# A change to a kernel

A Trainium2 kernel in Tile for eight cores. Each change is traced through the code before it is run; then its result is given, and at the end why.

## The inputs

From the reference program:

~~~python
kernel_name = 'mk_flamingo_gated_d1_seqx_r8_4a287d'
~~~

The reference program's inputs, by name, type and shape, before any split over the cores:

~~~text
x: bfloat16 [8, 128, 256]
ctx_2048: bfloat16 [8, 128, 256]
g_xattn: bfloat16 [1]
g_ffn: bfloat16 [1]
L0_xattn_ssm_kernel: bfloat16 [16, 256]
L0_xattn_D: bfloat16 [16]
L0_ffn_gating_w: bfloat16 [256, 8]
L0_ffn_w1: bfloat16 [8, 256, 1024]
L0_ffn_b1: bfloat16 [8, 1024]
L0_ffn_w2: bfloat16 [8, 1024, 256]
L0_ffn_b2: bfloat16 [8, 256]
~~~

## The kernel

This version passes the check below.

~~~python
from contextlib import ExitStack
import numpy as np
import ml_dtypes
from concourse import mybir
import concourse.bass as bass
BF = mybir.dt.bfloat16
F16 = mybir.dt.float16
F32 = mybir.dt.float32
U32 = mybir.dt.uint32
ALU = mybir.AluOpType
ACT = mybir.ActivationFunctionType
ALL = ("core_a", "core_b", "hbm")
CAP = 320
NT = 384
def input_shard_spec():
    return {
        "x": (None, ALL, None),
        "ctx_2048": (None, ALL, None),
        "L0_xattn_ssm_kernel": (ALL, None),
        "L0_xattn_D": (ALL,),
        "L0_ffn_w1": (ALL, None, None),
        "L0_ffn_b1": (ALL, None),
        "L0_ffn_w2": (ALL, None, None),
        "L0_ffn_b2": (ALL, None),
    }
def _consts():
    p = np.arange(128)
    return -(p[:, None] >= p[None, :]).astype(np.float32).astype(ml_dtypes.bfloat16)
def _consts16():
    iota = np.broadcast_to(np.arange(1, NT + 1, dtype=np.float32), (128, NT))
    eye = np.eye(128, dtype=np.float32)
    return np.concatenate([eye, iota], axis=1).astype(np.float16)
def _consts32():
    p = np.arange(128, dtype=np.float32)
    last = p % (CAP - 256) + 257
    cols = [p + 1, p + 129, last] + [np.full(128, i, np.float32) for i in range(8)]
    return np.stack(cols, axis=1).astype(np.float32)
def kernel(tc, ins, outs):
    with tc.manual_schedule():
        _body(tc, ins, outs)
def _body(tc, ins, outs):
    nc = tc.nc
    x, ctx = ins["x"], ins["ctx_2048"]
    kern, Dp = ins["L0_xattn_ssm_kernel"], ins["L0_xattn_D"]
    gw, w1, b1, w2, b2 = (ins["L0_ffn_" + k] for k in ("gating_w", "w1", "b1", "w2", "b2"))
    g1, g2 = ins["g_xattn"], ins["g_ffn"]
    out = outs[0]
    G = [list(range(8))]
    V, S, P, PE, SP = nc.vector, nc.scalar, nc.gpsimd, nc.tensor, nc.sync
    cbf = nc.inline_tensor(_consts(), name="cbf")
    c16 = nc.inline_tensor(_consts16(), name="c16")
    c32 = nc.inline_tensor(_consts32(), name="c32")
    with ExitStack() as es:
        sb = es.enter_context(tc.sbuf_pool(name="sb", bufs=1))
        ps = es.enter_context(tc.psum_pool(name="ps", bufs=1))
        def st(shape, dt, name):
            return sb.tile(shape, dt, name=name)
        def pw(shape, dt, name):
            return ps.tile(shape, dt, name=name, tag="w", bufs=4)
        def pz(shape, dt, name, tag):
            return pw(shape, dt, name) if tag == "w" else ps.tile(shape, dt, name=name, tag=tag)
        xs, cs = st([128, 256], BF, "xs"), st([128, 256], BF, "cs")
        ds = st([128, 2], BF, "ds")
        DI = st([128, 2, 128], BF, "DI")
        gs = st([128, 2], BF, "gs")
        K = st([128, 128], BF, "K")
        K16 = st([128, 128 + NT], F16, "K16")
        K32 = st([128, 11], F32, "K32")
        Wg = st([128, 2, 8], F16, "Wg")
        Th = [st([128, 256], BF, f"Th{h}") for h in range(2)]
        kp = st([2, 384], BF, "kp")
        gt = st([128, 2, 8], BF, "gt")
        W1 = st([128, 2, 1024], BF, "W1")
        W1c = st([128, 2, 1024], BF, "W1c")
        cmb = st([128, 1024], BF, "cmb")
        TD = st([128, 2, 128], BF, "TD")
        W2 = st([128, 8, 256], BF, "W2")
        b1r = st([8, 128], BF, "b1r")
        b2b = st([128, 256], BF, "b2b")
        ones = st([128, 128], BF, "ones")
        I = st([128, 128], BF, "I")
        eps = st([128, 1], F32, "eps")
        mean1 = st([128, 128], BF, "mean1")
        hT = st([128, 8, CAP], BF, "hT")
        dum = ps.tile([128, 512], F32, name="dum", tag="dum")
        wm = st([128, 512], BF, "wm")
        def warm(n, cols=512):
            for _ in range(n):
                PE.matmul(dum[:, 0:cols], wm[:, 0:128], wm[:, 0:cols], start=True, stop=True)
        V.memset(kp[:, 0:128], 0.0)
        V.memset(wm[:], 0.0)
        V.memset(ones[:], 1.0)
        S.preload_act_table_set("natural_log_exp_and_others")
        P.dma_start(out=xs[:], in_=x[:, :, :].rearrange("b c l -> (b c) l"))
        P.dma_start(out=gs[:, 0:1], in_=g1[:].rearrange("(o h) -> o h", o=1).broadcast_to([128, 1]))
        SP.dma_start(out=kp[:, 128:384], in_=kern[:, :])
        SP.dma_start(out=cs[:], in_=ctx[:, :, :].rearrange("b c l -> (b c) l"))
        SP.dma_start(out=ds[:], in_=Dp[:].rearrange("(o h) -> o h", o=1).broadcast_to([128, 2]))
        SP.dma_start(out=gt[:], in_=gw[:, :].rearrange("(k p) e -> p k e", p=128))
        P.affine_select(I[:], ones[:], pattern=[[-1, 128]], compare_op=ALU.is_equal, fill=0.0, base=0, channel_multiplier=1)
        for h in range(2):
            row = kp[h : h + 1, :]
            src = bass.AP(tensor=row.tensor, offset=row.offset + 128, ap=[list(row.ap[0]), [-1, 128], [1, 256]])
            SP.dma_start(out=Th[h][:], in_=src)
        TA, TB = ([t[:, k * 128 : k * 128 + 128] for t in Th] for k in range(2))
        SP.dma_start(out=W1[:], in_=w1[0, :, :].rearrange("(k p) h -> p k h", p=128))
        SP.dma_start(out=K32[:], in_=c32[:, :])
        SP.dma_start(out=K[:], in_=cbf[:, :])
        SP.dma_start(out=K16[:], in_=c16[:, :])
        SP.dma_start(out=gs[:, 1:2], in_=g2[:].rearrange("(o h) -> o h", o=1).broadcast_to([128, 1]))
        V.memset(eps[:], 1e-5)
        V.memset(mean1[:], -1.0 / 256.0)
        gf = st([128, 2], F32, "gf")
        tg = st([128, 2], F32, "tg")
        oT = st([128, 2, 128], BF, "oT")
        def gate(k):
            g = slice(k, k + 1)
            V.tensor_scalar(gf[:, g], gs[:, g], 30.0, 2.0, ALU.min, ALU.mult)
            S.activation(gf[:, g], gf[:, g], ACT.Exp)
            yield
            yield V.tensor_scalar(gf[:, g], gf[:, g], 1.0, -0.5, ALU.add, ALU.mult)
            yield V.reciprocal(gf[:, g], gf[:, g])
            yield V.tensor_scalar(tg[:, g], gf[:, g], 1.0, None, ALU.add)
        bst = st([128, 6], F32, "bst")
        mv = st([128, 2], F32, "mv")
        rs = st([128, 1], F32, "rs")
        q = st([128, 256], BF, "q")
        cT = st([128, 2, 128], BF, "cT")
        xT = st([128, 2, 128], BF, "xT")
        qT = st([128, 2, 128], BF, "qT")
        def transposes(src_t):
            pt = pw([128, 2, 128], BF, "pt")
            for k in range(2):
                PE.transpose(pt[:, k, :], src_t[:, k * 128 : (k + 1) * 128], I[:])
            return pt
        warm(4)
        V.bn_stats(bst[:], xs[:])
        V.bn_aggr(mv[:], bst[:])
        mr = st([128, 8, 2], BF, "mr")
        xr = st([128, 8, 256], BF, "xr")
        nrr = st([128, 8, 1], F32, "nrr")
        wr = st([128, 8, 1], F32, "wr")
        PIECES = [(6, 2), (5, 1), (4, 1), (3, 1), (2, 1), (1, 1), (0, 1)]
        NP = len(PIECES)
        sd = [st([128, 8, 32 * n], BF, f"sd{k}") for k, (_, n) in enumerate(PIECES)]
        rv = [st([128, 8, 32 * n], BF, f"rv{k}") for k, (_, n) in enumerate(PIECES)]
        fw = [st([128, 2, 256], BF, f"fw{k}") for k in range(4)]
        fa = [fw[b0 // 2][:, b0 % 2 : b0 % 2 + n, :] for b0, n in PIECES]
        fo = [st([128, 32 * n], BF, f"fo{k}") for k, (_, n) in enumerate(PIECES)]
        xo = [st([128, 32 * n], BF, f"xo{k}") for k, (_, n) in enumerate(PIECES)]
        outs_all = [mr[:], xr[:], nrr[:], wr[:]] + [t[:] for t in rv + fw]
        cc = es.enter_context(tc.collective(replica_groups=G, shared_outs=outs_all, sems=10 + NP))
        P.tensor_tensor(
            DI[:], I[:].unsqueeze(1).broadcast_to([128, 2, 128]), ds[:].unsqueeze(2).broadcast_to([128, 2, 128]), ALU.mult
        )
        def unmix(dst, pt):
            S.copy(dst[:].rearrange("p m (c b) -> p m c b", b=8), pt[:].rearrange("p m (b c) -> p m c b", b=8))
        unmix(cT, transposes(cs))
        gate0 = gate(0)
        S.activation(rs[:], mv[:, 1:2], ACT.Ln, bias=1e-5)
        next(gate0)
        S.activation(rs[:], rs[:], ACT.Exp, scale=-0.5)
        ptx = transposes(xs)
        warm(3)
        kv = [[st([128, 8, 8, 8], BF, f"kv{m}{h}") for h in range(2)] for m in range(2)]
        cTv = cT[:].rearrange("p m (h i b) -> p m h i b", h=2, b=8)
        def mkkv(m, h, eng):
            a = cTv[:, m, h].unsqueeze(2).broadcast_to([128, 8, 8, 8])
            bq = cTv[:, m, h].unsqueeze(1).broadcast_to([128, 8, 8, 8])
            eng.tensor_tensor(kv[m][h][:], a, bq, ALU.mult)
        mkkv(0, 0, V)
        next(gate0)
        V.tensor_scalar(q[:], xs[:], mv[:, 0:1], rs[:], ALU.subtract, ALU.mult)
        next(gate0)
        V.tensor_tensor(TD[:, 0], TA[0], DI[:, 0, :], ALU.add)
        next(gate0)
        mkkv(1, 1, P)
        mkkv(0, 1, V)
        mkkv(1, 0, P)
        unmix(xT, ptx)
        V.tensor_tensor(TD[:, 1], TA[1], DI[:, 1, :], ALU.add)
        qTv = qT[:].rearrange("p m (h i b) -> p m h i b", h=2, b=8)
        Pm = [st([128, 8, 2, 8, 8], BF, f"Pm{l}") for l in range(2)]
        ysb = [[st([128, 8, 8, 8], BF, f"ysb{l}{h}") for h in range(2)] for l in range(2)]
        own = {(0, 0): 4, (0, 1): 2, (1, 1): 2, (1, 0): 4}
        ytag = {(0, 0): ("x20", "x21"), (0, 1): ("w", "w"), (1, 1): ("w", "w"), (1, 0): ("dum", "w")}
        def rows(l, h, g):
            return slice(0, own[l, h]) if g == 0 else slice(own[l, h], 8)
        def kvf(m, h, r):
            return kv[m][h][:, r].rearrange("p i j b -> p (i j b)")
        def ytiles(l, h):
            y = {g: pz([128, (own[l, h], 8 - own[l, h])[g], 8, 8], F32, f"y{g}", ytag[l, h][g]) for g in (1, 0)}
            return [y[0], y[1]]
        def terms(l, h):
            return [(TD[:, h], 1), (TB[h], 0)] if l else [(TD[:, h], 0)]
        def conv(l, h):
            y = ytiles(l, h)
            todo = terms(l, h)
            for k, (a, m) in enumerate(todo):
                for g in range(2):
                    b = kvf(m, h, rows(l, h, g))
                    PE.matmul(y[g][:].rearrange("p i j b -> p (i j b)"), a, b, start=(k == 0), stop=(k == len(todo) - 1))
            return y
        def via_act(l, h, y):
            S.copy(ysb[l][h][:, rows(l, h, 1)], y[1][:])
        def qmul(l, h, g, y):
            r = rows(l, h, g)
            src = y[0][:] if g == 0 else ysb[l][h][:, r]
            qq = qTv[:, l, h, r].unsqueeze(2).broadcast_to([128, r.stop - r.start, 8, 8])
            V.tensor_tensor(Pm[l][:, r, h], src, qq, ALU.mult)
        cm = dum[:, 0:8]
        PE.matmul(cm[:], mean1[:], gt[:, 0, :], start=True, stop=False)
        PE.matmul(cm[:], mean1[:], gt[:, 1, :], start=False, stop=True)
        ncs = st([128, 8], F32, "ncs")
        ptq = transposes(q)
        for m in range(2):
            S.mul(
                qT[:, m, :].rearrange("p (c b) -> p c b", b=8), ptq[:, m, :].rearrange("p (b c) -> p c b", b=8), tg[:, 0:1]
            )
        S.copy(ncs[:], cm[:])
        y00, y01, y11 = conv(0, 0), conv(0, 1), conv(1, 1)
        qmul(0, 0, 0, y00)
        via_act(0, 0, y00)
        qmul(0, 1, 0, y01)
        P.tensor_tensor(Wg[:], gt[:], ncs[:].unsqueeze(1).broadcast_to([128, 2, 8]), ALU.add)
        P.dma_start(out=b1r[:], in_=b1[0, :].rearrange("(k p) -> k p", p=128))
        P.dma_start(out=b2b[:], in_=b2[0:1, :].broadcast_to([128, 256]))
        qmul(0, 0, 1, y00)
        via_act(0, 1, y01)
        qmul(1, 1, 0, y11)
        qmul(0, 1, 1, y01)
        via_act(1, 1, y11)
        y10 = conv(1, 0)
        x2 = [ps.tile([128, 128], F32, name=f"x2{k}", tag=f"x2{k}") for k in range(2)]
        lg = ps.tile([128, 8], F32, name="lg", tag="lg")
        for l in range(2):
            PE.matmul(x2[l][:], xT[:, l, :], I[:], start=True, stop=False)
            PE.matmul(lg[:], xT[:, l, :], Wg[:, l, :], start=(l == 0), stop=False)
        qmul(1, 0, 0, y10)
        qmul(1, 1, 1, y11)
        via_act(1, 0, y10)
        qmul(1, 0, 1, y10)
        xb = st([128, 256], BF, "xb")
        def lhs(l, i):
            return Pm[l][:, i].rearrange("p h j b -> p (h j b)")
        def project(l, steps):
            for what, i in steps:
                if what:
                    PE.matmul(x2[l][:], lhs(l, i), I[:], start=False, stop=(i == 7))
                else:
                    PE.matmul(lg[:], lhs(l, i), Wg[:, l, :], start=False, stop=(l == 1 and i == 7))
        project(0, [(1, i) for i in range(8)] + [(0, i) for i in range(8)])
        S.copy(xb[:, 0:128], x2[0][:])
        project(1, [(w, i) for r in (range(2), range(2, 4), range(4, 8)) for w in (0, 1) for i in r])
        cw = []
        for k in range(2):
            c = pw([128, 512], F32, "cw")
            for j in range(2):
                PE.matmul(c[:], mean1[:], W1[:, j, k * 512 : k * 512 + 512], start=(j == 0), stop=(j == 1))
            cw.append(c)
        bst2 = st([128, 2, 6], F32, "bst2")
        mv2 = st([128, 2], F32, "mv2")
        rs2 = st([128, 1], F32, "rs2")
        mx = st([128, 8], F32, "mx")
        ix = st([128, 8], U32, "ix")
        eq = st([128, 8, 2], BF, "eq")
        mk = st([128, 8], F32, "mk")
        io8 = K32[:, 3:11]
        oe = st([128, 3, 256], BF, "oe")
        V.bn_stats(bst2[:, 0, :], xb[:, 0:128])
        V.max(mx[:], lg[:])
        V.max_index(ix[:], mx[:], lg[:])
        V.bn_stats(bst2[:, 1, :], x2[1][:])
        V.tensor_tensor(
            eq[:],
            io8.unsqueeze(2).broadcast_to([128, 8, 2]),
            ix[:, 0:2].unsqueeze(1).broadcast_to([128, 8, 2]),
            ALU.is_equal,
        )
        V.bn_aggr(mv2[:], bst2[:])
        V.tensor_tensor(mk[:], eq[:, :, 0], eq[:, :, 1], ALU.add)
        S.activation(rs2[:], mv2[:, 1:2], ACT.Ln, bias=1e-5)
        S.activation(rs2[:], rs2[:], ACT.Exp, scale=-0.5)
        S.copy(xb[:, 128:256], x2[1][:])
        S.copy(cmb[:, 0:512], cw[0][:])
        S.copy(cmb[:, 512:1024], cw[1][:])
        S.copy(W2[0:1, 0, 0:1], cmb[0:1, 1023:1024])
        SP.dma_start(out=W2[:], in_=w2[0, :, :].rearrange("(k p) d -> p k d", p=128))
        def center(c, eng):
            cc_ = slice(256 * c, 256 * c + 256)
            eng.tensor_tensor(W1c[:, :, cc_], W1[:, :, cc_], cmb[:, cc_].unsqueeze(1).broadcast_to([128, 2, 256]), ALU.add)
        nb = st([128, 1], F32, "nb")
        E = st([128, 8], F32, "E")
        Sm = st([128, 1], F32, "Sm")
        E2 = st([128, 8], F32, "E2")
        den = st([128, 1], F32, "den")
        wt = st([128, 8, 1], F32, "wt")
        def weights():
            yield V.tensor_tensor(E2[:], E[:], mk[:], ALU.mult)
            yield V.reduce_sum(den[:], E2[:], axis=mybir.AxisListType.X)
            yield V.scalar_tensor_tensor(den[:], Sm[:], 1e-8, den[:], ALU.mult, ALU.add)
            yield V.reciprocal(den[:], den[:])
            yield V.tensor_scalar(wt[:, :, 0], E2[:], den[:], tg[:, 1:2], ALU.mult, ALU.mult)
        a2a, ag = "R p S f -> S p R f", "R p f -> S p R f"
        tok = "R (c b) S f -> S (R c) b f"
        def send(k, dst, src, **kw):
            return cc.remote_dma_broadcast_einops(dst[:], src[:], remote_sem=cc.sems[k], **kw)
        def sendf(k, dst, src, **kw):
            d = dst[:].rearrange("p b l -> p (b l)").rearrange("p (s f) -> p s f", s=8)
            return cc.remote_dma_broadcast_einops(d, src[:], remote_sem=cc.sems[k], local_sem=cc.sems[9 + NP], **kw)
        def recv(k, dst, n):
            cc.wait_inc(cc.sems[k], n, acquire=[dst[:]])
        xrv = xr[:].rearrange("p b (h f) -> p h b f", h=2)
        def sendx(h):
            return cc.remote_dma_broadcast_einops(
                xrv[:, h], xb[:, h * 128 : h * 128 + 128], remote_sem=cc.sems[1 + 3 * h], repeat="R (c b) f -> S (R c) b f", sizes={"b": 8}
            )
        n1 = sendx(0)
        n0 = send(0, mr, eq, rearrange=tok, sizes={"b": 8})
        n2 = send(2, nrr, rs2, repeat="R (c b) f -> S (R c) b f", sizes={"b": 8})
        n4 = sendx(1)
        recv(0, mr, n0)
        I16, IO = K16[:, 0:128], K16[:, 128 : 128 + NT]
        incb = st([128, 8], BF, "incb")
        pe16 = st([128, 8], F16, "pe16")
        pos = st([128, 8], F32, "pos")
        ms = st([128, 8], F32, "ms")
        b1T = st([128, 8], F32, "b1T")
        posB = st([128, 1024], F16, "posB")
        pp = pw([128, 8], F32, "pp")
        V.tensor_tensor_scan(incb[:], mr[:, :, 0], mr[:, :, 1], 0.0, ALU.add, ALU.add)
        for k in range(2):
            PE.matmul(pp[:], K[:], mr[:, :, k], start=(k == 0), stop=False)
        PE.matmul(pp[:], ones[:], incb[:], start=False, stop=True)
        b1p = pw([128, 8], BF, "b1p")
        PE.transpose(b1p[:], b1r[:], I[0:8, 0:8])
        b2T = st([128, 2], F32, "b2T")
        b2p = pz([128, 2], F32, "b2p", "dum")
        for k in range(2):
            PE.matmul(b2p[:, k : k + 1], b2b[0:1, k * 128 : k * 128 + 128], ones[0:1, 0:1], start=True, stop=True)
        V.tensor_tensor(ms[:], mr[:, :, 0], mr[:, :, 1], ALU.add)
        V.scalar_tensor_tensor(pos[:], pp[:], 1.0, ms[:], ALU.add, ALU.mult)
        V.scalar_tensor_tensor(pe16[:], pp[:], 1.0, ms[:], ALU.add, ALU.mult)
        def spread(hh):
            pr = ps.tile([128, 512], F32, name="pr", tag=f"x2{hh}")
            for r in range(4):
                rr = hh * 4 + r
                PE.matmul(pr[:, r * 128 : (r + 1) * 128], pe16[:, rr : rr + 1].broadcast_to([128, 128]), I16, start=True, stop=True)
            return pr
        S.copy(posB[:, 0:512], spread(0)[:])
        for c in range(4):
            center(c, P)
        cc.wait_inc(cc.sems[1], n1, acquire=[xrv[:, 0]])
        recv(2, nrr, n2)
        cc.wait_inc(cc.sems[4], n4, acquire=[xrv[:, 1]])
        wid = [min(CAP, 128 * b + 128) for b in range(8)]
        Dt = [st([128, wid[b]], BF, f"D{b}") for b in range(8)]
        pb = [pw([128, CAP], F32, f"pb{k}") for k in range(2)]
        wsteps = weights()
        order = [7, 6, 5, 4, 3, 2, 0, 1]
        for j, b in enumerate(order):
            V.tensor_scalar(Dt[b][:], IO[:, 0 : wid[b]], pos[:, b : b + 1], nrr[:, b, :], ALU.is_equal, ALU.mult)
        V.tensor_scalar(nb[:], mx[:, 0:1], rs2[:], -1.0, ALU.mult, ALU.mult)
        V.tensor_copy(b1T[:], b1p[:])
        gate1 = gate(1)
        next(gate1)
        def disp(j, k):
            b = order[j]
            PE.matmul(
                pb[k][:, 0 : wid[b]], xr[:, b, k * 128 : (k + 1) * 128], Dt[b][:], start=(j == 0), stop=(j == 7)
            )
        for k in range(2):
            disp(0, k)
            disp(1, k)
        for j in (2, 3):
            for k in range(2):
                disp(j, k)
        for k in range(2):
            for j in range(4, 8):
                disp(j, k)
        S.activation(E[:], lg[:], ACT.Exp, bias=nb[:], scale=rs2[:], accum_out=Sm[:])
        bT = st([128, 2, CAP], BF, "bT")
        V.tensor_copy(bT[:, 0, :], pb[0][:])
        S.copy(bT[:, 1, :], pb[1][:])
        pid = P.partition_id()
        xrf = xr[:].rearrange("p b l -> p (b l)")
        for k, (b0, n) in enumerate(PIECES):
            P.tensor_copy(xo[k][:], xrf[:, bass.ds(pid * (32 * n) + b0 * 256, 32 * n)])
        CT = st([128, 3, 1024], BF, "CT")
        posB1 = spread(1)
        S.copy(b2T[:], b2p[:])
        S.copy(posB[:, 512:1024], posB1[:])
        def chosen(k):
            V.tensor_scalar(CT[:, k, 128 * k :], posB[:, 128 * k :], K32[:, k : k + 1], None, ALU.is_equal)
        for _ in gate1:
            pass
        hps = {}
        def ffn1(m, k):
            if m not in hps:
                hps[m] = pz([128, CAP], F32, "hp", ("lg", "w", "w", "x20", "x21", "w", "w", "lg")[m])
            PE.matmul(hps[m][:], W1c[:, k, m * 128 : (m + 1) * 128], bT[:, k, :], start=(k == 0), stop=(k == 1))
        def relu(m):
            if m % 2 == 0:
                S.activation(hT[:, m, :], hps[m][:], ACT.Relu, bias=b1T[:, m : m + 1])
            else:
                V.tensor_scalar(hT[:, m, :], hps[m][:], b1T[:, m : m + 1], 0.0, ALU.add, ALU.max)
        for m in range(4):
            ffn1(m, 0)
        for m in range(4):
            ffn1(m, 1)
            relu(m)
        for m in range(4, 8):
            ffn1(m, 0)
            ffn1(m, 1)
            relu(m)
        next(wsteps)
        chosen(0)
        next(wsteps)
        chosen(2)
        next(wsteps)
        chosen(1)
        for _ in wsteps:
            pass
        n3 = send(3, wr, wt, rearrange=tok, sizes={"b": 8})
        recv(3, wr, n3)
        def ffn2(s, ms=range(8), op=None):
            if op is None:
                op = pz([128, 256], F32, "op", ("w", "x21")[s])
            for m in ms:
                PE.matmul(op[:], hT[:, m, s * 128 : (s + 1) * 128], W2[:, m, :], start=(m == 0), stop=(m == 7))
            if ms[-1] == 7:
                V.tensor_tensor(oe[:, s, :], op[:], b2b[:], ALU.add)
            return op
        ffn2(0)
        for d in range(2):
            opT = pz([128, 64], F32, "opT", ("w", "x20")[d])
            for m in range(8):
                PE.matmul(opT[:], W2[:, m, d * 128 : d * 128 + 128], hT[:, m, 256:320], start=(m == 0), stop=(m == 7))
            both = oT[:, d, :].rearrange("p (o f) -> p o f", o=2)
            S.activation(both, opT[:].unsqueeze(1).broadcast_to([128, 2, 64]), ACT.Identity, bias=b2T[:, d : d + 1])
        oq = pz([128, 2, 128], BF, "oq", "dum")
        op1 = ffn2(1, range(0, 5))
        for d in range(2):
            PE.transpose(oq[:, d, :], oT[:, d, :], I[:])
        ffn2(1, range(5, 8), op1)
        S.copy(oe[:, 2, :], oq[:].rearrange("p d f -> p (d f)"))
        cps = {}
        def comb(b, ss):
            use = [s for s in ((0, 2, 1) if b > 5 else (2, 0, 1)) if s <= b]
            if b not in cps:
                cps[b] = pz([128, 256], F32, "cp", ("x21", "dum", "x20", "w", "w", "lg", "w", "w")[b])
            for s in ss:
                if s in use:
                    k = slice(64 * (b % 2), 64 * (b % 2) + 64) if s == 2 else slice(0, 128)
                    PE.matmul(
                        cps[b][:], CT[k, s, b * 128 : (b + 1) * 128], oe[k, s, :], start=(s == use[0]), stop=(s == use[-1])
                    )
        def scale(b):
            k = [i for i, (b0, n) in enumerate(PIECES) if b0 <= b < b0 + n][0]
            j = (b - PIECES[k][0]) * 256
            o = sd[k][:].rearrange("p s f -> p (s f)")[:, j : j + 256]
            if b % 2 == 0:
                S.mul(o, cps[b][:], wr[:, b, :])
            else:
                V.tensor_scalar(o, cps[b][:], wr[:, b, :], None, ALU.mult)
        def total(k):
            fp = pz([128, 32 * PIECES[k][1]], F32, "fp", "w")
            for r in range(8):
                PE.matmul(fp[:], I[:], rv[k][:, r, :], start=(r == 0), stop=(r == 7))
            V.tensor_tensor(fo[k][:], fp[:], xo[k][:], ALU.add)
        def out_piece(k):
            total(k)
            return sendf(5 + NP + PIECES[k][0] // 2, fa[k], fo[k], repeat=ag)
        def give(k):
            n = send(5 + k, rv[k], sd[k], rearrange=a2a, local_sem=cc.sems[9 + NP])
            recv(5 + k, rv[k], n)
        comb(7, [0])
        comb(6, [0])
        for b in range(7, 1, -1):
            comb(b, [2])
        last = [b0 for b0, _ in PIECES]
        for b in range(7, -1, -1):
            comb(b, [1] if b > 5 else [0, 1])
            scale(b)
            if b in last:
                give(last.index(b))
        incs = [0] * 4
        for k, (b0, n) in enumerate(PIECES):
            incs[b0 // 2] += out_piece(k)
            if b0 % 2 == 0:
                recv(5 + NP + b0 // 2, fw[b0 // 2], incs[b0 // 2])
        linc = nc.gpsimd.remote_dma_broadcast_local_sem_inc
        cc.wait_inc(cc.sems[9 + NP], 2 * NP * linc, acquire_for_writing=[t[:] for t in sd + fo], block_collective=True)
        for k in (3, 2, 1, 0):
            SP.dma_start(out=out[2 * k : 2 * k + 2, :, :].rearrange("b p l -> p b l"), in_=fw[k][:])
~~~

## The check

Each version is built for the chip and then run in the instruction-level simulator with its race detector on. The run must end, and the outputs must be finite and agree with the reference within bounds. A version can fail by a data race, a semaphore race, a deadlock, NaN or inf, wrong values, a read of memory that it has not written, or a refusal by the build. The simulator fills memory that was never written with NaN and refuses most reads of bytes that still belong to an earlier tile. Tile gives a tile its slot at its first write; tiles of one tag take their slots in the order in which the code first writes them, while other ready work may be reordered; a deadlock over slots is found when the kernel is built.

## Change 1, to the kernel above

~~~diff
--- before.py
+++ after.py
@@ -3,6 +3,7 @@
 import ml_dtypes
 from concourse import mybir
 import concourse.bass as bass
+from concourse.replica_groups import get_cc_xor_peer_info
 BF = mybir.dt.bfloat16
 F16 = mybir.dt.float16
 F32 = mybir.dt.float32
@@ -134,8 +135,6 @@
                 PE.transpose(pt[:, k, :], src_t[:, k * 128 : (k + 1) * 128], I[:])
             return pt
         warm(4)
-        V.bn_stats(bst[:], xs[:])
-        V.bn_aggr(mv[:], bst[:])
         mr = st([128, 8, 2], BF, "mr")
         xr = st([128, 8, 256], BF, "xr")
         nrr = st([128, 8, 1], F32, "nrr")
@@ -146,10 +145,14 @@
         rv = [st([128, 8, 32 * n], BF, f"rv{k}") for k, (_, n) in enumerate(PIECES)]
         fw = [st([128, 2, 256], BF, f"fw{k}") for k in range(4)]
         fa = [fw[b0 // 2][:, b0 % 2 : b0 % 2 + n, :] for b0, n in PIECES]
-        fo = [st([128, 32 * n], BF, f"fo{k}") for k, (_, n) in enumerate(PIECES)]
+        slots = [f.rearrange("p b l -> p (b l)").rearrange("p (s f) -> p s f", s=8) for f in fa]
         xo = [st([128, 32 * n], BF, f"xo{k}") for k, (_, n) in enumerate(PIECES)]
+        for f in fw:
+            V.memset(f[:], 0.0)
         outs_all = [mr[:], xr[:], nrr[:], wr[:]] + [t[:] for t in rv + fw]
         cc = es.enter_context(tc.collective(replica_groups=G, shared_outs=outs_all, sems=10 + NP))
+        V.bn_stats(bst[:], xs[:])
+        V.bn_aggr(mv[:], bst[:])
         P.tensor_tensor(
             DI[:], I[:].unsqueeze(1).broadcast_to([128, 2, 128]), ds[:].unsqueeze(2).broadcast_to([128, 2, 128]), ALU.mult
         )
@@ -467,10 +470,7 @@
             fp = pz([128, 32 * PIECES[k][1]], F32, "fp", "w")
             for r in range(8):
                 PE.matmul(fp[:], I[:], rv[k][:, r, :], start=(r == 0), stop=(r == 7))
-            V.tensor_tensor(fo[k][:], fp[:], xo[k][:], ALU.add)
-        def out_piece(k):
-            total(k)
-            return sendf(5 + NP + PIECES[k][0] // 2, fa[k], fo[k], repeat=ag)
+            V.tensor_tensor(slots[k][:, 0, :], fp[:], xo[k][:], ALU.add)
         def give(k):
             n = send(5 + k, rv[k], sd[k], rearrange=a2a, local_sem=cc.sems[9 + NP])
             recv(5 + k, rv[k], n)
@@ -484,12 +484,29 @@
             scale(b)
             if b in last:
                 give(last.index(b))
-        incs = [0] * 4
-        for k, (b0, n) in enumerate(PIECES):
-            incs[b0 // 2] += out_piece(k)
-            if b0 % 2 == 0:
-                recv(5 + NP + b0 // 2, fw[b0 // 2], incs[b0 // 2])
+        for k in range(NP):
+            total(k)
         linc = nc.gpsimd.remote_dma_broadcast_local_sem_inc
-        cc.wait_inc(cc.sems[9 + NP], 2 * NP * linc, acquire_for_writing=[t[:] for t in sd + fo], block_collective=True)
+        loc = cc.sems[9 + NP]
+        for arm in tc.SwitchCoreId([mybir.EngineType.Pool], n=256):
+            r = arm.logical % 8
+            if r:
+                to = get_cc_xor_peer_info(arm.logical, r, node_id_4=arm.node_id_4)
+                for k, (b0, n) in enumerate(PIECES):
+                    cc.remote_dma(
+                        slots[k][:, r, :],
+                        slots[k][:, 0, :],
+                        remote_sem=cc.sems[5 + NP + b0 // 2],
+                        pid=to.peer_pid,
+                        routing_id=to.peer_routing_id,
+                        dma_engine_mask=to.peer_dma_mask,
+                        local_sem=loc,
+                    )
+                cc.wait_inc(loc, NP * (linc + bin(to.peer_dma_mask).count("1")), acquire_for_writing=[t[:] for t in sd + fw], block_collective=True)
+            else:
+                inc = sum(bin(get_cc_xor_peer_info(arm.logical, p, node_id_4=arm.node_id_4).peer_dma_mask).count("1") for p in range(1, 8))
+                for g in (3, 2, 1, 0):
+                    cc.wait_inc(cc.sems[5 + NP + g], inc * sum(b0 // 2 == g for b0, _ in PIECES), acquire=[fw[g][:]])
+                cc.wait_inc(loc, NP * linc, acquire_for_writing=[t[:] for t in sd], block_collective=True)
         for k in (3, 2, 1, 0):
             SP.dma_start(out=out[2 * k : 2 * k + 2, :, :].rearrange("b p l -> p b l"), in_=fw[k][:])
~~~

### Trace

1. The hunks in order.
   - Import of `get_cc_xor_peer_info`.
   - `bn_stats`/`bn_aggr` move to after `tc.collective`.
   - `fo` goes. `slots` appears: 8-slot views of the `fw` pieces.
   - Four V memsets zero `fw` before the collective opens.
   - `total` writes `slots[k][:, 0, :]`. `out_piece` goes, and with it every `repeat=ag` broadcast.
   - The tail becomes seven `total(k)` calls, then a Pool-only `SwitchCoreId`. Arms with r != 0 send slot 0 to a peer's slot r; arm r == 0 waits on `cc.sems[5 + NP + g]`. All arms wait on `loc`. The final `out` DMAs are unchanged.

2. Moved statistics. First reader of `mv`: `S.activation(rs[:], mv[:, 1:2], ACT.Ln, bias=1e-5)`, printed after `unmix(cT, ...)`. The pair is now written before the P `DI` product, still ahead of that read and of `V.tensor_scalar(q[:], xs[:], mv[:, 0:1], ...)`. The tile framework derives the V-to-S wait from tile accesses. Closed.

3. Shapes of `slots`. Piece 0 is (6, 2): `fa[0]` is `fw[3][:, 0:2, :]`, 512 elements, 8 slots of 64. Piece 1 is (5, 1): `fw[2][:, 1:2, :]`, 256 elements, 8 slots of 32. Piece 6 is (0, 1): `fw[0][:, 0:1, :]`, slots of 32. `fp` is 32*n wide: 64, 32, 32. `xo[k]` has the same widths, so operands match. V reads one PSUM tensor and one SBUF tensor and writes BF16 to SBUF, as before with `fo`. Legal.

4. Could a memset of `fw` land on top of a remote write into core 0? The memsets are printed before `cc = es.enter_context(tc.collective(... shared_outs=outs_all ...))`, and `fw` is in `outs_all`, so they precede the point at which those buffers are offered to peers. Independently of that entry, a core r sends only after `total(k)`, which needs `rv[k]` from all eight cores. Core 0 contributes to `rv` after long V work queued behind the memsets on V's strict FIFO. Closed by that data chain.

5. Bytes on core 0: local V writes slot 0, peers write slots 1 to 7. For piece 1 those are elements 0..31 and 32..255 of the row; for piece 0, 0..63 and 64..511. Disjoint. Each sender r reads its own slot 0, which V wrote, and targets `slots[k][:, r, :]`; the Pool send waits on V's write through the tile dependency.

6. Peer choice. With arm.logical = 5, r = 5, the xor peer is 5 ^ 5 = 0. With 13, r = 5, 13 ^ 5 = 8, again the first of its eight. The old broadcast `R p f -> S p R f` also put rank R into slot R, so core 0 ends with the same layout as before.

7. Arrival counts. Core 0 waits, for g = 3, inc * 1 (piece 0 only); for g = 2, inc * 2 (pieces 1, 2); g = 1, pieces 3, 4; g = 0, pieces 5, 6. `inc` sums the bit counts of seven masks. Senders issue one DMA per piece on `cc.sems[5 + NP + b0 // 2]`, matching 7 senders x 1 or 2 pieces. The mask is taken from core 0's side of each pair, the sender's from its own; equal bit counts are assumed by the code, and the lines of `get_cc_xor_peer_info` are left out. Only the full total is awaited, so no intermediate value can satisfy the wait early, consistent with the Trainium skill's DMA page: only the full increment means all data landed.

8. `loc`. Seven `give` calls add 7 * linc on every core. Senders add seven masks' bits more and wait for 7 * (linc + bits); core 0 sends nothing and waits for 7 * linc. The old total 2 * NP * linc was seven `give` plus seven `sendf`, so the new constants agree. On cores 1 to 7 nothing increments or waits on the four gather semaphores. No cycle: core 0 waits on senders, senders wait only for their own completion.

9. PSUM: `fp` takes tag "w" with 4 bufs, seven tiles in order. The fifth needs the first's V reader, printed before it. No cycle.

10. Final store on core 0: `fw[g]` is acquired for all four groups, and slot 0 is V-written. All 2 x 256 columns are filled with real data.

11. Final store on core 5: which values are in `fw`? The old code filled all eight slots on every core through `sendf` with `repeat=ag`. Now only the `remote_dma` lines carry results, and every one goes to the xor peer, core 0. On core 5 slot 0 of each piece holds core 5's own sum, which belongs at slot 5, and slots 1..7 still hold `V.memset(f[:], 0.0)`. For row b = 5 that is columns 0..31 with data of columns 160..191, and columns 32..255 zero.

12. Does any line keep that from `out`? The four `SP.dma_start(out=out[2 * k : 2 * k + 2, ...], in_=fw[k][:])` stand outside the switch, so every core stores it. `input_shard_spec` shards inputs only; nothing printed declares `out` as sharded or belonging to core 0 alone. The memset makes these reads defined, hence finite, not NaN. Which cores' outputs the comparison reads is not printed.

13. Weighing. Order, counts and addresses close, the riskiest being peers writing slots 1 to 7 of core 0, closed by the four `cc.wait_inc(... acquire=[fw[g][:]])`. What stands on every schedule is that seven of eight cores store zeros over 7/8 of their columns, with the remaining eighth misplaced. The forecast is finite wrong values on those cores; it would pass only if core 0's output alone is compared.

Verdict before the run: it gives wrong values (chance of passing: 42 in 100).

### Result

The version passed the check.

## Why change 1 passed

A near version failed with a data race:

~~~text
concourse.bass_interp.WorkerRaceCondition: Worker process crashed during simulation: 1 (exit code 1)
Worker 1 raised bass_rust.RaceCondition: Multi-core race on fw3_186: prior op issued by core 0, current op issued by core 6 (detected on core 0)
WRITE(fw3_186) without proper synchronization with prior op WRITE(fw3_186) which is core 0 Pool instruction #29, but this WRITE is only synchronized with core 0 Pool instructions through #18.
Prior Instruction I-444 :  PL Memset out=[dt.bfloat16@fw3_186_set:[[512, 128], [1, 512]]] mode=Const constant=0  update:S[Pool_88]+=11 layer=timed_kernel
[cut]
~~~

From that version to this one:

~~~diff
--- before.py
+++ after.py
@@ -136,6 +136,4 @@
             return pt
         warm(4)
-        V.bn_stats(bst[:], xs[:])
-        V.bn_aggr(mv[:], bst[:])
         mr = st([128, 8, 2], BF, "mr")
         xr = st([128, 8, 256], BF, "xr")
@@ -150,6 +148,10 @@
         slots = [f.rearrange("p b l -> p (b l)").rearrange("p (s f) -> p s f", s=8) for f in fa]
         xo = [st([128, 32 * n], BF, f"xo{k}") for k, (_, n) in enumerate(PIECES)]
+        for f in fw:
+            V.memset(f[:], 0.0)
         outs_all = [mr[:], xr[:], nrr[:], wr[:]] + [t[:] for t in rv + fw]
         cc = es.enter_context(tc.collective(replica_groups=G, shared_outs=outs_all, sems=10 + NP))
+        V.bn_stats(bst[:], xs[:])
+        V.bn_aggr(mv[:], bst[:])
         P.tensor_tensor(
             DI[:], I[:].unsqueeze(1).broadcast_to([128, 2, 128]), ds[:].unsqueeze(2).broadcast_to([128, 2, 128]), ALU.mult
@@ -388,6 +390,4 @@
         for k, (b0, n) in enumerate(PIECES):
             P.tensor_copy(xo[k][:], xrf[:, bass.ds(pid * (32 * n) + b0 * 256, 32 * n)])
-        for f in fw:
-            P.memset(f[:], 0.0)
         CT = st([128, 3, 1024], BF, "CT")
         posB1 = spread(1)
~~~

The place to check is core 0's `fw`: it is zeroed locally, and peers then write slots 1 to 7 of it remotely. Two writers on different cores need an order. Here `V.memset(f[:], 0.0)` stands before `tc.collective(... shared_outs=outs_all ...)`, and `outs_all` includes `fw`, so the zeroing is done before peers may write.

The near version zeroed with `P.memset(f[:], 0.0)` after the `xo` copies, long after the collective opened. Its message names exactly that: a Pool Memset of `fw3_186`, core 0 Pool instruction #29, while core 6's write is synchronized only with Pool instructions through #18. Nothing that core 6 had waited for tied its write to that Pool memset. The rule comes from the message: a peer's write must be ordered after the owner's prior local write of the same bytes.

Arrival is closed by `cc.wait_inc(cc.sems[5 + NP + g], ...)` with `acquire=[fw[g][:]]`. That call executes nothing itself; the later `out` reads of `fw[g]` wait for the count, and after the join they wait for the largest count over the arms, which is core 0's. The other cores store zeros and a misplaced slice, yet the run passed, so the check evidently did not hold those outputs against the reference.

On a chip. No chip run of this version is shown, and a pass in the simulator leaves that open.

The trace in hindsight. Step 13 went wrong, on step 12. Step 12 admitted that the compared cores are "not printed", yet step 13 ranked "seven of eight cores store zeros" as a fault "on every schedule". That every core's `out` is compared was assumed. The design pointed the other way: `if r:` sends only to the core with `arm.logical % 8` equal to 0, and only the `else:` arm announces arrivals in `fw` with `acquire=`, a deliberate gather to one core.

Step 4 found the right place. Both of its arguments fit the repair, which changed the memset's place and its engine together, so the run does not show which of the two the detector needed. Step 8's "nothing increments or waits" on cores 1 to 7 is inexact: the join pads those arms to core 0's count. Step 8's "wait for 7 * (linc + bits)" for the senders is right: 7 * linc for the `give` calls and seven masks' bits for the `remote_dma` calls, as in `NP * (linc + ...)`. The old-total comparison holds: 2 * 7 * linc.

To carry over. When a buffer that peers write gets a new local fill, check that the fill precedes the collective's opening, or a send that waits on it and that the writing peer has waited for before its write. When a broadcast becomes a gather to one core, do not assume that every core's output is compared.
